# A change to a kernel

A Trainium2 kernel in raw Bass. Each change is traced through the code before it is run; then its result is given, and at the end why.

## The inputs

From the reference program:

~~~python
kernel_name = 'mk_macaron_d1_jaxref_r8_30e8dd'
_drawn_inputs = setup_inputs
def setup_inputs(seed: int=0):
    np.random.seed(seed)
    _w = jnp.asarray
    def _L0_attn_setup():
        import jax, jax.numpy as jnp
        import numpy as np
        B, T, D = (4, 256, 128)
        NUM_HEADS, HEAD_DIM = (16, 64)
        ROPE_THETA = 10000.0
        def precompute_freqs_cis(dim, max_seq_len, theta=10000.0):
            inv_freq = 1.0 / theta ** (jnp.arange(0, dim, 2, dtype=jnp.float32) / dim)
            freqs = jnp.outer(jnp.arange(max_seq_len, dtype=jnp.float32), inv_freq)
            return (jnp.cos(freqs), jnp.sin(freqs))
        def apply_rotary_emb(x, cos, sin):
            c = cos[None, None, :, :]
            s = sin[None, None, :, :]
            x1, x2 = jnp.split(x.astype(jnp.float32), 2, axis=-1)
            return jnp.concatenate([x1 * c - x2 * s, x1 * s + x2 * c], axis=-1).astype(x.dtype)
        key = jax.random.key(seed)
        ks = jax.random.split(key, 5)
        scale = 1.0 / np.sqrt(D)
        return {'x': jax.random.normal(ks[0], (B, T, D), dtype=jnp.float32), 'wq': jax.random.normal(ks[1], (NUM_HEADS * HEAD_DIM, D), dtype=jnp.float32) * scale, 'wk': jax.random.normal(ks[2], (NUM_HEADS * HEAD_DIM, D), dtype=jnp.float32) * scale, 'wv': jax.random.normal(ks[3], (NUM_HEADS * HEAD_DIM, D), dtype=jnp.float32) * scale, 'wo': jax.random.normal(ks[4], (D, NUM_HEADS * HEAD_DIM), dtype=jnp.float32) * scale}
    _L0_attn_in = _L0_attn_setup()
    def _L0_ffn_setup():
        import jax, jax.numpy as jnp
        import numpy as np
        DIM = 128
        HIDDEN = 384
        SCALE = 1.0 / 127.0
        def _dequant(w_int, dtype):
            return w_int.astype(dtype) * jnp.asarray(SCALE, dtype)
        key = jax.random.key(seed)
        k_x, k_g, k_u, k_d = jax.random.split(key, 4)
        x = jax.random.normal(k_x, (4, 256, DIM), dtype=jnp.float32)
        w_gate = jax.random.randint(k_g, (HIDDEN, DIM), -127, 128, dtype=jnp.int32)
        w_up = jax.random.randint(k_u, (HIDDEN, DIM), -127, 128, dtype=jnp.int32)
        w_down = jax.random.randint(k_d, (DIM, HIDDEN), -127, 128, dtype=jnp.int32)
        return {'x': x, 'w_gate': w_gate, 'w_up': w_up, 'w_down': w_down}
    _L0_ffn_in = _L0_ffn_setup()
    _d = {'L0_attn_x': _L0_attn_in['x'], 'L0_attn_wq': _L0_attn_in['wq'], 'L0_attn_wk': _L0_attn_in['wk'], 'L0_attn_wv': _L0_attn_in['wv'], 'L0_attn_wo': _L0_attn_in['wo'], 'L0_ffn_w_gate': _L0_ffn_in['w_gate'], 'L0_ffn_w_up': _L0_ffn_in['w_up'], 'L0_ffn_w_down': _L0_ffn_in['w_down']}
    _x0 = _d['L0_attn_x']
    _d['L0_attn_x'] = jax.random.normal(jax.random.fold_in(jax.random.key(seed), 1), (4, 1024, 128), dtype=_x0.dtype)
    del _x0
    return _d
def setup_inputs(seed=0):
    import zlib
    import numpy as np
    out = dict(_drawn_inputs(seed))
    spreads = {}
    factors = {'L0_attn_wq': 8.0, 'L0_attn_wk': 8.0, 'L0_attn_wv': 8.0, 'L0_attn_wo': 8.0}
    for name, (base, spread) in spreads.items():
        noise = np.random.default_rng([zlib.crc32(name.encode()), seed]).standard_normal(out[name].shape)
        drawn = base * np.exp(spread * noise) if base else spread * noise
        out[name] = jnp.asarray(drawn.astype(out[name].dtype))
    for name, factor in factors.items():
        out[name] = (out[name] * factor).astype(out[name].dtype)
    return out
~~~

## The kernel

This version passes the check below. Parts that the changes do not touch are left out, as marked.

~~~python
import concourse.bass as bass
from concourse import mybir
from collections import namedtuple
from contextlib import ExitStack
F32 = mybir.dt.float32
F32R = mybir.dt.float32r
BF16 = mybir.dt.bfloat16
INT32 = mybir.dt.int32
ACT = mybir.ActivationFunctionType
ALU = mybir.AluOpType
AX = mybir.AxisListType
BATCH, SEQ, DIM = 4, 1024, 128
HEADS, HEAD_DIM, HIDDEN = 16, 64, 384
# ... lines 14 to 18 left out
P = 128
CHUNK = 512
N_CHUNKS = TOKENS // CHUNK
FF_TILES = HIDDEN // P
PAIRS = HEADS // 2
ALL_PAIRS = BATCH * PAIRS
BLOCKS = SEQ // P
HALF = HEAD_DIM // 2
# ... lines 27 to 29 left out
def some(count):
    return not isinstance(count, int) or count > 0
def settle(engine):
    engine.nop(nofuse=True)
# ... lines 34 to 38 left out
def macaron_half(nc, tag, x, x_arrived, x_rest_arrived, weights, mean_of, eps_col, mem_a, mem_b, banks, xn_out,
                 x_out, stored, ahead):
    (gate_high, gate_low), (up_high, up_low), w_down = weights
    with ExitStack() as ctx:
        def sem(name):
            return ctx.enter_context(nc.semaphore(f"{tag}_{name}"))
        def sb(name, shape, dt=F32):
            return ctx.enter_context(nc.sbuf_tensor(f"{tag}_{name}", shape, dt))
# ... lines 47 to 56 left out
        high_done, low_done = sem("high_done"), sem("low_done")
# ... lines 58 to 70 left out
        def cols(c):
# ... lines 72 to 80 left out
        with nc.Block() as block:
# ... lines 82 to 295 left out
            def _(sp):
                def body(i):
                    for u in range(2):
                        c = 2 * i + u
                        if norm_b:
                            sp.wait_ge(xn_b_low_done, c + 1)
                            sp.dma_start(xn_out[:, :, cols(c)], xn_b_parts[u][:].bitcast(F32)).then_inc(stored[u], 16)
                        else:
                            sp.wait_ge(x_done, c + 1)
                            sp.dma_start(x_out[:, cols(c)], x[:, cols(c)]).then_inc(stored[u], 16)
                if norm_b:
                    for n in range(PAIRS // 2):
                        sp.wait_ge(w_low_done, n + 1)
                        for pair in (2 * n, 2 * n + 1):
                            sp.dma_start(ahead.w_out[pair], w_parts[:, pair, :, :].bitcast(F32)).then_inc(w_stored, 16)
                body(0)
                if norm_b:
                    sp.wait_ge(w_stored, 16 * PAIRS)
                    for u in range(2):
                        sp.wait_ge(stored[u], 16)
                    sp.dma_start(ahead.w_qk[:].bitcast(F32), ahead.w_out[0][:, :, 0:256]).then_inc(ahead.qk_loaded, 16)
                    sp.dma_start(ahead.w_v[:].bitcast(F32), ahead.w_out[0][:, :, 256:512]).then_inc(ahead.v_loaded, 16)
                    sp.dma_start(ahead.xn_cur[:].bitcast(F32), xn_out[:, :, 0:SEQ]).then_inc(ahead.xn_loaded, 16)
# ... lines 319 to 323 left out
def attention(nc, x, xn_dram, xn_stored, wo_pairs, ahead_of, cos, sin, tables_arrived, constants,
              probs_mem, v_stage, banks):
    ones64, tri_mask, ident, ident16, mask16 = constants
# ... lines 327 to 329 left out
    with ctx:
        def sb(name, shape, dt=F32):
            return ctx.enter_context(nc.sbuf_tensor(name, shape, dt))
# ... lines 333 to 354 stand in the diff
        probs = probs_mem[:].rearrange("p (s h c) -> p s h c", s=4, h=2)
# ... lines 356 to 388 stand in the diff
        def proj_unit(p2, u, n):
            return 12 * p2 + 8 * u + n + 1
        def v_unit(quad, n):
            return 12 * quad + 4 + n + 1
        def sums_through(p, s):
# ... lines 394 to 409 stand in the diff
                        pe.wait_ge(xn_loaded, 16 * (p2 + 1))
                freed = proj_unit(p2, u, 0 if ahead else n) - 1
                if some(freed):
                    pe.wait_ge(proj_free, freed)
                out = (ahead_banks[n] if ahead else proj_bank)[:]
                w, xs = slice(t * P, (t + 1) * P), slice(c * CHUNK, (c + 1) * CHUNK)
                nc.tensor.matmul(out, w_qk[:, 0, w], xn_cur[:, 0, xs], start=True, stop=False)
                nc.tensor.matmul(out, w_qk[:, 0, w], xn_cur[:, 1, xs], start=False, stop=False)
                nc.tensor.matmul(out, w_qk[:, 1, w], xn_cur[:, 0, xs], start=False, stop=True).then_inc(proj_full, 1)
# ... lines 419 to 445 stand in the diff
                if some(2 * NS * p + 2 * s + h - 1):
                    pe.wait_ge(probs_done, 2 * NS * p + 2 * s + h - 1)
                nc.tensor.matmul(scores[h][:, x0:], k_hh[u][h][:, j * P:(j + 1) * P], q_hl[u][h][:, q], start=True, stop=False)
                if s in DIAG:
                    nc.tensor.matmul(scores[h][:, x0:x0 + P], ident16[:], mask16[:], start=False, stop=False)
                nc.tensor.matmul(scores[h][:, x0:], k_l1[u][h][:, j * P:(j + 1) * P], q_hm[u][h][:, q], start=False,
                                 stop=True).then_inc(scores_full, 1)
            def times_v(p, u, s):
                c, j = STEPS[s]
                x0 = first_col(s)
                if j == 0:
                    if some(2 * (p - 1) + c + 1):
                        pe.wait_ge(head_done, 2 * (p - 1) + c + 1)
                pe.wait_ge(probs_done, 2 * NS * p + 2 * s + 2)
                for h in range(2):
                    last = nc.tensor.matmul(out_bank[c][HEAD_DIM * h:HEAD_DIM * (h + 1), x0:],
                                            v_cur[:, u, j, HEAD_DIM * h:HEAD_DIM * (h + 1)], probs[:, s % SLOTS, h, x0:],
                                            start=(j == 0), stop=(s == LAST[c]))
                last.then_inc(out_step, 1)
            def sum_probs(p, c):
                pe.wait_ge(sum_step, sums_through(p, LAST[c]))
# ... lines 467 to 473 stand in the diff
                if c == 0:
                    pe.wait_ge(wo_loaded[u], 16 * (i + 1))
                pe.wait_ge(head_done, 2 * p + c + 1)
                pe.wait_ge(norm_free, 4 * p + 2 * c + 1)
                nc.tensor.matmul(norm_bank[:], wo_cur[:, u, :], head_out[:, c, :], start=True, stop=True).then_inc(norm_full, 1)
            def pair(i, u, first, last):
                p = 2 * i + u
                has_prev, has_next, has_next2 = not (first and u == 0), not (last and u == 1), not last
                for s in range(NS):
# ... lines 483 to 494 stand in the diff
                        times_v(p - 1, 1 - u, s - LAG + NS)
                    if s == 2 and has_prev:
                        sum_probs(p - 1, 1)
# ... lines 498 to 525 stand in the diff
                for u in range(2):
# ... lines 527 to 531 left out
            sum_probs(ALL_PAIRS - 1, 1)
# ... lines 533 to 557 stand in the diff
                    if some(copied0):
                        act.wait_ge(v_copied[0], copied0)
                    if some(copied1):
                        act.wait_ge(v_copied[1], copied1)
                nc.scalar.activation(v_stage[:, 2 * n:2 * n + 2, :], proj_bank[:].rearrange("p (b d) -> p b d", b=2),
                                     ACT.Copy).then_inc(proj_free, 1)
# ... lines 564 to 573 left out
            def invert(p, c):
                act.wait_ge(norm_full, 4 * p + 2 * c + 1)
                if some(2 * p + c):
                    act.wait_ge(inv_done, 2 * p + c)
                nc.scalar.activation(ln_sum[:], norm_bank[:], ACT.Ln).then_inc(norm_free, 1)
                act.wait_ge(norm_free, 4 * p + 2 * c + 1)
                if some(2 * (p - 1) + c + 1):
                    act.wait_ge(head_done, 2 * (p - 1) + c + 1)
                nc.scalar.activation(inv_sum[:, c, :], ln_sum[:], ACT.Exp, scale=-1.0).then_inc(inv_done, 1)
            def pair(i, u, first, last):
                p = 2 * i + u
                has_prev, has_next2 = not (first and u == 0), not last
# ... lines 586 to 610 stand in the diff
                for u in range(2):
# ... lines 612 to 614 left out
            invert(ALL_PAIRS - 1, 1)
# ... lines 616 to 662 stand in the diff
                dve.wait_ge(out_step, NS * p + LAST[c] + 1)
                if some(4 * (p - 1) + 2 * c + 2):
                    dve.wait_ge(norm_full, 4 * (p - 1) + 2 * c + 2)
                nc.vector.tensor_tensor(head_out[:, c, :], out_bank[c][:], inv_sum[:, c, :], ALU.mult).then_inc(head_done, 1)
            def add_to_x(p, batch, c):
                dve.wait_ge(norm_full, 4 * p + 2 * c + 2)
                cols = bass.ds(batch * SEQ + c * CHUNK, CHUNK)
                nc.vector.tensor_tensor(x[:, cols], norm_bank[:], x[:, cols], ALU.add).then_inc(norm_free, 1)
            def pair(i, u, first, last):
# ... lines 672 to 709 stand in the diff
                for u in range(2):
# ... lines 711 to 713 left out
            normalise(ALL_PAIRS - 1, 1)
# ... lines 715 to 726 stand in the diff
                if (c, j) == (1, 0):
                    return
                pool.wait_ge(probs_done, 2 * NS * p + 2 * s + 2)
                if j == 0 or (c, j) == (1, 1):
                    if some(4 * (p - 1) + 2 * c + 1):
# ... lines 732 to 734 left out
                if (c, j) == (0, 0):
# ... lines 736 to 742 stand in the diff
                        last = nc.gpsimd.tensor_tensor(acc[:, x0:], probs[:, (s - 1) % SLOTS, h, x0:], new, ALU.add)
                    else:
                        last = nc.gpsimd.tensor_tensor(acc[:, x0:], acc[:, x0:], new, ALU.add)
                last.then_inc(sum_step, 1)
# ... lines 747 to 762 stand in the diff
                for u in range(2):
# ... lines 764 to 767 left out
        def _(sp):
            def load_qk(w_index):
                sp.dma_start(w_qk[:].bitcast(F32), w_split[w_index][:, :, 0:256]).then_inc(qk_loaded, 16)
            def load_v_and_xn(w_index, batch):
                sp.dma_start(w_v[:].bitcast(F32), w_split[w_index][:, :, 256:512]).then_inc(v_loaded, 16)
# ... lines 773 to 805 stand in the diff
                    load_wo(1 - u, (2 * i + u + 1) % PAIRS)
# ... lines 807 to 826 stand in the diff
                for u in range(2):
# ... lines 828 to 832 left out
def macaron(nc, x_t, w_gate_t, w_up_t, w_down_t, w_qkv, wo_pairs, cos_d, sin_d, y_t):
    xn_dram = nc.dram_tensor("xn_scratch", [P, 2, TOKENS], F32, kind="Internal").ap()
    w_split = nc.dram_tensor("w_scratch", [PAIRS, P, 2, 512], F32, kind="Internal").ap()
    ctx = ExitStack()
    with ctx:
        def sb(name, shape, dt=F32):
            return ctx.enter_context(nc.sbuf_tensor(name, shape, dt))
# ... lines 840 to 842 left out
        cos, sin = sb("cos", [P, SEQ]), sb("sin", [P, SEQ])
        split_weights = [[sb(f"w_{n}_{part}", [P, HIDDEN], F32R) for part in ("high", "low")] for n in ("gate", "up")]
        w_down = sb("w_down", [P, FF_TILES, DIM])
        mean_of, eps_col = sb("mean_of", [P, P]), sb("eps_col", [P, 1])
        ones64, tri_mask, ident = sb("ones64", [P, HEAD_DIM]), sb("tri_mask", [P, CHUNK]), sb("ident", [P, P])
# ... lines 848 to 852 left out
        def sem(name):
            return ctx.enter_context(nc.semaphore(name))
        x_arrived, x_rest_arrived, tables_arrived = sem("x_arrived"), sem("x_rest_arrived"), sem("tables_arrived")
        w_arrived, qk_loaded, v_loaded, xn_loaded = (sem(n) for n in ("w_arrived", "qk_loaded", "v_loaded", "xn_loaded"))
        first_half = ctx.enter_context(ExitStack())
        w_plain = first_half.enter_context(nc.sbuf_tensor("w_plain", [P, PAIRS, 512], F32))
        ahead = Ahead(w_plain, w_arrived, w_split, w_qk, w_v, xn_cur, qk_loaded, v_loaded, xn_loaded)
        xn_stored, x_stored = ([sem(f"{n}_stored{u}") for u in range(2)] for n in ("xn", "x"))
        with ExitStack() as setup:
# ... lines 862 to 864 left out
            constants = setup.enter_context(nc.semaphore("constants"))
            dequantised, high_done, low_done = (setup.enter_context(nc.semaphore(n)) for n in (
                "dequantised", "w_high_done", "w_low_done"))
            with nc.Block() as block:
# ... lines 869 to 881 left out
                def _(dve):
# ... lines 883 to 889 left out
                    for n in range(2):
# ... lines 891 to 893 left out
                        high, low = split_weights[n]
# ... lines 895 to 898 left out
                    nc.vector.tensor_scalar(w_down[:].rearrange("p k d -> p (k d)"), w_int[2][:], DEQUANT, None,
                                            ALU.mult).then_inc(dequantised, 1)
# ... lines 901 to 921 left out
        attention(nc, x, xn_dram, xn_stored, wo_pairs, ahead, cos, sin, tables_arrived,
                  (ones64, tri_mask, ident, ident16, mask16), shared_a, v_stage, banks)
        macaron_half(nc, "second", x, None, None, weights, mean_of, eps_col, mem_a, mem_b, banks, None, y_t,
                     x_stored, None)
def kernel(L0_attn_x, L0_attn_wq, L0_attn_wk, L0_attn_wv, L0_attn_wo, L0_ffn_w_gate, L0_ffn_w_up, L0_ffn_w_down):
    import numpy as np
    import concourse.bacc as bacc
# ... lines 929 to 935 stand in the diff
    angles = np.outer(inv_freq, np.arange(SEQ, dtype=np.float32)).astype(np.float32)
    c, s = np.cos(angles).astype(np.float32), np.sin(angles).astype(np.float32)
    arrays = {
        "x_t": np.ascontiguousarray(np.asarray(L0_attn_x).reshape(TOKENS, DIM).T),
# ... lines 940 to 951 stand in the diff
    r = run_bass_kernel_spmd(nc, [arrays], core_ids=[0])
    return np.asarray(r.results[0]["y_t"]).T.reshape(BATCH, SEQ, DIM)
~~~

## The check

Each version is built for the chip and then run in the instruction-level simulator with its race detector on. The run must end, and the outputs must be finite and agree with the reference within bounds. A version can fail by a data race, a semaphore race, a deadlock, NaN or inf, wrong values, a read of memory that it has not written, or a refusal by the build. The simulator fills memory that was never written with NaN and refuses most reads of bytes that still belong to an earlier tile.

## Change 1, to the kernel above

~~~diff
--- before.py
+++ after.py
@@ -333,22 +333,19 @@
         def sem(name):
             return ctx.enter_context(nc.semaphore(name))
         wo_cur = sb("wo_cur", [P, 2, DIM])
-        high = [[sb(f"high_{t}{u}", [P, SEQ], F32R) for t in "qk"] for u in range(2)]
-        low = [[sb(f"low_{t}{u}", [P, SEQ], F32R) for t in "qk"] for u in range(2)]
+        parts = [sb(f"parts{u}", [P, 2, 2, SEQ], F32R) for u in range(2)]
         k_hh = [[sb(f"k_hh{u}{h}", [P, SEQ], F32R) for h in range(2)] for u in range(2)]
         q_hl = [[sb(f"q_hl{u}{h}", [P, SEQ], F32R) for h in range(2)] for u in range(2)]
         k_l1 = [[sb(f"k_l1{u}{h}", [HEAD_DIM + 1, SEQ], F32R) for h in range(2)] for u in range(2)]
         q_hm = [[sb(f"q_hm{u}{h}", [HEAD_DIM + 1, SEQ], F32R) for h in range(2)] for u in range(2)]
         v_cur = sb("v_cur", [P, 2, BLOCKS, P])
-        swapped = sb("swapped", [P, CHUNK])
-        t_cos = sb("t_cos", [P, CHUNK])
-        t_sin = sb("t_sin", [P, CHUNK])
-        rotated = sb("rotated", [P, CHUNK])
+        terms = sb("terms", [P, 4, CHUNK])
+        rotated = sb("rotated", [P, 2, CHUNK])
         max_scratch = sb("max_scratch", [P, CHUNK])
-        max_left = sb("max_left", [P, 2 * BLOCKS])
-        max_all = sb("max_all", [P, 2 * BLOCKS])
-        neg_max_rows = sb("neg_max_rows", [2 * BLOCKS, P], F32R)
-        psum_p = [[sb(f"psum_p{c}{h}", [P, CHUNK]) for h in range(2)] for c in range(2)]
+        max_left = sb("max_left", [P, BLOCKS])
+        max_all = [sb(f"max_all{c}", [P, P]) for c in range(2)]
+        neg_max_rows = [sb(f"neg_max_rows{c}", [BLOCKS, P], F32R) for c in range(2)]
+        psum_p = sb("psum_p", [P, 2, 2, CHUNK])
         ln_sum = sb("ln_sum", [P, CHUNK])
         inv_sum = sb("inv_sum", [P, 2, CHUNK])
         head_out = sb("head_out", [P, 2, CHUNK])
@@ -356,33 +353,38 @@
         scores, out_bank = banks[0:2], banks[2:4]
         max_bank, proj_bank, norm_bank = banks[4:6], banks[6], banks[7]
         ahead_banks = banks[0:4]
-        swapped_of, rotated_of = (swapped, inv_sum[:, 0, :]), (rotated, inv_sum[:, 1, :])
-        t_cos_of, t_sin_of = (t_cos, head_out[:, 0, :]), (t_sin, head_out[:, 1, :])
-        ones_done = sem("ones_done")
+        terms_of = (terms[:], psum_p[:].rearrange("p c h n -> p (c h) n"))
+        rotated_of = (rotated[:], head_out[:])
+        ones_done, zeros_done = sem("ones_done"), sem("zeros_done")
         wo_loaded = [sem(f"wo_loaded{u}") for u in range(2)]
-        filled = [sem(f"filled{u}") for u in range(2)]
+        filled_qk = [[sem(f"filled_qk{u}{c}") for c in range(2)] for u in range(2)]
+        filled_low = [sem(f"filled_low{u}") for u in range(2)]
+        max_sent = [[sem(f"max_sent{u}{c}") for c in range(2)] for u in range(2)]
         v_copied = [sem(f"v_copied{u}") for u in range(2)]
         proj_full, proj_free = sem("proj_full"), sem("proj_free")
-        swap_done, rope_done, add_done = sem("swap_done"), sem("rope_done"), sem("add_done")
-        high_done, split_done = sem("high_done"), sem("split_done")
+        add_done, high_done, split_done = sem("add_done"), sem("high_done"), sem("split_done")
         max_full, max_free = sem("max_full"), sem("max_free")
         max_ready = sem("max_ready")
         scores_full, probs_done = sem("scores_full"), sem("probs_done")
         out_step, sum_step = sem("out_step"), sem("sum_step")
         norm_full, norm_free = sem("norm_full"), sem("norm_free")
-        ln_sum_done, inv_done, head_done = sem("ln_sum_done"), sem("inv_done"), sem("head_done")
+        inv_done, head_done = sem("inv_done"), sem("head_done")
         STEPS = [(0, j) for j in (0, 1, 3, 2)] + [(1, j) for j in (0, 1, 7, 2, 6, 3, 5, 4)]
         LAST = [3, 11]
         NS = len(STEPS)
         DIAG = [s for s, (c, j) in enumerate(STEPS) if j >= 4 * c]
         SUMS = [s for s, (c, j) in enumerate(STEPS) if (c, j) != (1, 0)]
-        MAX_TILES = [(h, i, c) for h in range(2) for i in range(BLOCKS) for c in range(i // 4 + 1)]
-        NT = len(MAX_TILES) + 1
-        TILES_OF_STEP = [2, 4, 2, 4, 2, 4, 2, 4, 0, 0, 0, 0]
-        FIRST_TILE = [sum(TILES_OF_STEP[:s]) for s in range(len(STEPS))]
         LAG = 2
         SLOTS = 4
-        N_FILL = 16 * 14
+        MAX_UNITS = ([(0, h, i, 0) for h in range(2) for i in range(4)] + [(0, None, None, None)] +
+                     [(1, h, i, k) for h in range(2) for i in range(4, 8) for k in range(2)] + [(1, None, None, None)])
+        NT = len(MAX_UNITS)
+        ROWS_UNIT = [8, NT - 1]
+        MAX_AHEAD = {4: (0, 1), 5: (2, 3), 6: (5, 6), 7: (8, 9), 8: (11, 12), 9: (15, 16), 10: (18, 19), 11: (22, 23)}
+        MAX_BEHIND = {5: (4,), 6: (7,), 7: (10,), 8: (13, 14), 9: (17,), 10: (20, 21), 11: (24,)}
+        N_QK, N_LOW, N_SENT = 16 * 8, 16 * 4, 16 * 2
+        PROJ_AT = {0: 0, 1: 1, 2: 2, 3: 3}
+        V_AT = {(0, 5): 0, (0, 7): 1, (0, 9): 2, (0, 11): 3}
         def first_col(s):
             c, j = STEPS[s]
             return max(0, P * (j - 4 * c))
@@ -394,16 +396,11 @@
             return len(SUMS) * p + len([t for t in SUMS if t <= s])
         def sums_before(p, s, back):
             return sums_through(p, s - back) if s >= back else sums_through(p - 1, s - back + NS)
-        PROJ_AT = {1: 0, 3: 1, 5: 2, 7: 3}
-        ROPE_AT = {s + 1: n for s, n in PROJ_AT.items()}
-        HIGH_AT = {s + 2: n for s, n in PROJ_AT.items()}
-        SPLIT_AT = {s + 3: n for s, n in PROJ_AT.items()}
-        V_AT = {(0, 9): 0, (0, 10): 1, (0, 11): 2, (1, 0): 3}
         block = ctx.enter_context(nc.Block())
         @block.tensor
         def _(pe):
             def project(p2, u, n, ahead=False):
-                t, c = divmod(n, 2)
+                c, t = divmod(n, 2)
                 if n == 0:
                     pe.wait_ge(qk_loaded, 16 * (2 * p2 + u + 1))
                     if u == 0:
@@ -419,27 +416,29 @@
             def project_v(quad, n):
                 if n == 0:
                     pe.wait_ge(v_loaded, 16 * (quad + 1))
-                if some(v_unit(quad, n) - 1):
-                    pe.wait_ge(proj_free, v_unit(quad, n) - 1)
+                pe.wait_ge(proj_free, v_unit(quad, n) - 1)
                 for b in range(2):
                     out, keys = proj_bank[:, 256 * b:256 * (b + 1)], slice((2 * n + b) * P, (2 * n + b + 1) * P)
                     nc.tensor.matmul(out, xn_cur[:, 0, keys], w_v[:, 0, :], start=True, stop=False)
                     nc.tensor.matmul(out, xn_cur[:, 0, keys], w_v[:, 1, :], start=False, stop=False)
                     last = nc.tensor.matmul(out, xn_cur[:, 1, keys], w_v[:, 0, :], start=False, stop=True)
                 last.then_inc(proj_full, 1)
-            def max_tile(p, u, k):
-                h, i, c = MAX_TILES[k]
-                w = CHUNK if c < i // 4 else P * (i % 4 + 1)
-                if some(NT * p + k - 1 + (k == 0)):
-                    pe.wait_ge(max_free, NT * p + k - 1 + (k == 0))
-                rows = slice(HEAD_DIM * h, HEAD_DIM * (h + 1))
-                nc.tensor.matmul(max_bank[k % 2][:, 0:w], high[u][0][rows, i * P:(i + 1) * P],
-                                 high[u][1][rows, c * CHUNK:c * CHUNK + w], start=True, stop=True).then_inc(max_full, 1)
-            def max_to_rows(p):
-                pe.wait_ge(max_ready, p + 1)
-                pe.wait_ge(max_free, NT * p + NT - 2)
-                nc.tensor.matmul(max_bank[0][0:2 * BLOCKS, 0:P], max_all[:], ident[:], start=True, stop=True).then_inc(max_full, 1)
-            def score(p, u, s, h):
+            def max_unit(p, i, u, k):
+                c, h, q, keys = MAX_UNITS[k]
+                if k in (0, ROWS_UNIT[0] + 1):
+                    pe.wait_ge(filled_qk[u][c], N_QK * (i + 1))
+                if k in ROWS_UNIT:
+                    pe.wait_ge(max_free, NT * p + k)
+                    if c == 1:
+                        pe.wait_ge(max_ready, p + 1)
+                    nc.tensor.transpose(max_bank[k % 2][:, 0:P], max_all[c][:], ident[:]).then_inc(max_full, 1)
+                else:
+                    if some(NT * p + k - 1):
+                        pe.wait_ge(max_free, NT * p + k - 1)
+                    w = CHUNK if keys < c else P * (q % 4 + 1)
+                    nc.tensor.matmul(max_bank[k % 2][:, 0:w], q_hl[u][h][:, q * P:(q + 1) * P],
+                                     k_hh[u][h][:, keys * CHUNK:keys * CHUNK + w], start=True, stop=True).then_inc(max_full, 1)
+            def score(p, i, u, s, h):
                 c, j = STEPS[s]
                 x0 = first_col(s)
                 q = slice(c * CHUNK + x0, (c + 1) * CHUNK)
@@ -467,7 +466,7 @@
                 if some(4 * p + 2 * c):
                     pe.wait_ge(norm_free, 4 * p + 2 * c)
                 for h in range(2):
-                    last = nc.tensor.matmul(norm_bank[HEAD_DIM * h:HEAD_DIM * (h + 1), :], ones64[:], psum_p[c][h][:],
+                    last = nc.tensor.matmul(norm_bank[HEAD_DIM * h:HEAD_DIM * (h + 1), :], ones64[:], psum_p[:, c, h, :],
                                             start=True, stop=True)
                 last.then_inc(norm_full, 1)
             def project_out(p, i, u, c):
@@ -483,12 +482,24 @@
                     if s == 0:
                         if first:
                             pe.wait_ge(ones_done, 4)
-                        pe.wait_ge(filled[u], N_FILL * (i + 1))
+                        pe.wait_ge(filled_low[u], N_LOW * (i + 1))
                         pe.wait_ge(v_copied[u], 16 * (i + 1))
-                    if s == 0 and has_next:
-                        pe.wait_ge(split_done, 4 * (p + 2))
+                        pe.wait_ge(max_sent[u][0], N_SENT * (i + 1))
+                    if s == 4:
+                        pe.wait_ge(max_sent[u][1], N_SENT * (i + 1))
                     for h in range(2):
-                        score(p, u, s, h)
+                        score(p, i, u, s, h)
+                    if s == 1 and has_prev:
+                        max_unit(p, i, u, ROWS_UNIT[1])
+                    if s in PROJ_AT and has_next2:
+                        project(i + 1, u, PROJ_AT[s])
+                    if has_next:
+                        for k in MAX_AHEAD.get(s, ()):
+                            max_unit(p + 1, i + u, 1 - u, k)
+                    if s == 4 and has_prev:
+                        project_out(p - 1, i - 1 + u, 1 - u, 1)
+                    if s == 8:
+                        project_out(p, i, u, 0)
                     if s >= LAG:
                         times_v(p, u, s - LAG)
                     elif has_prev:
@@ -498,28 +509,19 @@
                     if s == 6:
                         sum_probs(p, 0)
                     if has_next:
-                        for k in range(TILES_OF_STEP[s]):
-                            max_tile(p + 1, 1 - u, FIRST_TILE[s] + k)
-                    if s in PROJ_AT and has_next2:
-                        project(i + 1, u, PROJ_AT[s])
-                    if s == 4 and has_prev:
-                        project_out(p - 1, i - 1 + u, 1 - u, 1)
-                    if s == 8:
-                        project_out(p, i, u, 0)
+                        for k in MAX_BEHIND.get(s, ()):
+                            max_unit(p + 1, i + u, 1 - u, k)
                     if (u, s) in V_AT and has_next2:
                         project_v(i + 1, V_AT[u, s])
-                    if s == 8 and has_next:
-                        max_to_rows(p + 1)
             for n in range(4):
                 project(0, 0, n, ahead=True)
-            pe.wait_ge(split_done, 4)
-            for k in range(NT - 1):
-                max_tile(0, 0, k)
-                if k % 3 == 1 and k < 12:
-                    project_v(0, k // 3)
-                elif k % 3 == 1:
-                    project(0, 1, k // 3 - 4, ahead=True)
-            max_to_rows(0)
+            for n in range(4):
+                project_v(0, n)
+            for n in range(4):
+                project(0, 1, n, ahead=True)
+            pe.wait_ge(zeros_done, 2)
+            for k in range(NT):
+                max_unit(0, 0, 0, k)
             for u in range(2):
                 pair(0, u, True, False)
             with pe.Fori(1, ALL_PAIRS // 2 - 1) as i:
@@ -533,25 +535,18 @@
             project_out(ALL_PAIRS - 1, ALL_PAIRS // 2 - 1, 1, 1)
         @block.scalar
         def _(act):
-            def swap(p2, u, n, ahead=False):
-                act.wait_ge(proj_full, proj_unit(p2, u, n))
-                used = 4 * (2 * p2 + u) + n - ahead
-                if some(used):
-                    act.wait_ge(rope_done, used)
-                bank = ahead_banks[n] if ahead else proj_bank
-                for g in range(4):
-                    src = slice(HALF * (g ^ 1), HALF * (g ^ 1) + HALF)
-                    last = nc.scalar.activation(swapped_of[ahead and n % 2][HALF * g:HALF * (g + 1), :], bank[src, :], ACT.Copy)
-                last.then_inc(swap_done, 1)
-            def round_high(p2, u, n, ahead=False):
-                t, c = divmod(n, 2)
-                m = 4 * (2 * p2 + u) + n
-                if n == 0:
-                    if some(N_FILL * p2):
-                        act.wait_ge(filled[u], N_FILL * p2)
-                act.wait_ge(add_done, m + 1)
-                nc.scalar.activation(high[u][t][:, c * CHUNK:(c + 1) * CHUNK], rotated_of[ahead and n % 2][:],
-                                     ACT.Copy).then_inc(high_done, 1)
+            def round_high(p2, u, c, ahead=False):
+                m = 4 * (2 * p2 + u) + 2 * c
+                b = ahead and c
+                if c == 0:
+                    if some(N_QK * p2):
+                        act.wait_ge(filled_qk[u][0], N_QK * p2)
+                        act.wait_ge(filled_qk[u][1], N_QK * p2)
+                        act.wait_ge(filled_low[u], N_LOW * p2)
+                for t in range(2):
+                    act.wait_ge(add_done, m + t + 1)
+                    nc.scalar.activation(parts[u][:, 0, t, c * CHUNK:(c + 1) * CHUNK], rotated_of[b][:, t, :],
+                                         ACT.Copy).then_inc(high_done, 1)
             def keep_v(quad, n, copied0, copied1):
                 act.wait_ge(proj_full, v_unit(quad, n))
                 if n == 0:
@@ -586,25 +581,22 @@
                 for s in range(NS):
                     for h in range(2):
                         exponentials(p, s, h)
-                    if s in HIGH_AT and has_next2:
-                        round_high(i + 1, u, HIGH_AT[s])
-                    if s in PROJ_AT and has_next2:
-                        swap(i + 1, u, PROJ_AT[s])
+                    if s == 3 and has_next2:
+                        round_high(i + 1, u, 0)
+                    if s == 5 and has_next2:
+                        round_high(i + 1, u, 1)
                     if s == 2 and has_prev:
                         invert(p - 1, 1)
                     if s == 6:
                         invert(p, 0)
                     if (u, s) in V_AT and has_next2:
                         keep_v(i + 1, V_AT[u, s], 16 * (i + 1), 16 * (i + 1))
-            for u in range(2):
-                for n in range(5):
-                    if n < 4:
-                        swap(0, u, n, ahead=True)
-                    if n > 0:
-                        round_high(0, u, n - 1, ahead=True)
-                if u == 0:
-                    for n in range(4):
-                        keep_v(0, n, 0, 0)
+            for c in range(2):
+                round_high(0, 0, c, ahead=True)
+            for n in range(4):
+                keep_v(0, n, 0, 0)
+            for c in range(2):
+                round_high(0, 1, c, ahead=True)
             for u in range(2):
                 pair(0, u, True, False)
             with act.Fori(1, ALL_PAIRS // 2 - 1) as i:
@@ -616,47 +608,49 @@
         @block.vector
         def _(dve):
             def rope(p2, u, n, ahead=False):
-                c, b = n % 2, ahead and n % 2
+                c, t = divmod(n, 2)
                 m = 4 * (2 * p2 + u) + n
-                dve.wait_ge(swap_done, m + 1)
-                if some(m - ahead):
-                    dve.wait_ge(add_done, m - ahead)
+                b = ahead and c
+                cols = slice(c * CHUNK, (c + 1) * CHUNK)
+                dve.wait_ge(proj_full, proj_unit(p2, u, n))
+                used = m - t - (2 if ahead else 0)
+                if some(used):
+                    dve.wait_ge(add_done, used)
                 bank = ahead_banks[n] if ahead else proj_bank
-                nc.vector.tensor_tensor(t_cos_of[b][:], bank[:], cos[:, c * CHUNK:(c + 1) * CHUNK], ALU.mult).then_inc(proj_free, 1)
-                nc.vector.tensor_tensor(t_sin_of[b][:], swapped_of[b][:], sin[:, c * CHUNK:(c + 1) * CHUNK],
-                                        ALU.mult).then_inc(rope_done, 1)
-            def split(p2, u, n, ahead=False):
-                t, c = divmod(n, 2)
-                m = 4 * (2 * p2 + u) + n
+                by_cos, by_sin = (0, 2) if t == 0 else (3, 1)
+                nc.vector.tensor_tensor(terms_of[b][:, by_cos, :], bank[:], cos[:, cols], ALU.mult)
+                nc.vector.tensor_tensor(terms_of[b][:, by_sin, :], bank[:], sin[:, cols], ALU.mult).then_inc(proj_free, 1)
+            def split(p2, u, c, ahead=False):
+                m = 4 * (2 * p2 + u) + 2 * c
                 cols = slice(c * CHUNK, (c + 1) * CHUNK)
-                rotated = rotated_of[ahead and n % 2]
-                dve.wait_ge(high_done, m + 1)
-                nc.vector.tensor_tensor(low[u][t][:, cols], rotated[:], high[u][t][:, cols].bitcast(F32),
-                                        ALU.subtract).then_inc(split_done, 1)
+                for t in range(2):
+                    dve.wait_ge(high_done, m + t + 1)
+                    nc.vector.tensor_tensor(parts[u][:, 1, t, cols], rotated_of[ahead and c][:, t, :],
+                                            parts[u][:, 0, t, cols].bitcast(F32), ALU.subtract).then_inc(split_done, 1)
             def max_of(p, k):
-                h, i, c = MAX_TILES[k]
+                c, h, q, keys = MAX_UNITS[k]
                 dve.wait_ge(max_full, NT * p + k + 1)
-                col = slice(BLOCKS * h + i, BLOCKS * h + i + 1)
-                if c < i // 4:
+                col = slice(4 * h + q % 4, 4 * h + q % 4 + 1)
+                if keys < c:
                     nc.vector.reduce_max(max_left[:, col], max_bank[k % 2][:], AX.X).then_inc(max_free, 1)
                 else:
-                    w = P * (i % 4 + 1)
-                    if k:
+                    w = P * (q % 4 + 1)
+                    if some(NT * p + k):
                         dve.wait_ge(max_free, NT * p + k)
                     settle(dve)
                     nc.vector.tensor_tensor_reduce(out=max_scratch[:, 0:w], in0=max_bank[k % 2][:, 0:w],
                                                    in1=tri_mask[:, CHUNK - w:], scale=1.0, scalar=-3e38, op0=ALU.add,
-                                                   op1=ALU.max, accum_out=max_all[:, col]).then_inc(max_free, 1)
+                                                   op1=ALU.max, accum_out=max_all[c][:, col]).then_inc(max_free, 1)
             def join_max(p):
                 dve.wait_ge(max_free, NT * p + NT - 1)
-                both = max_all[:].rearrange("p (h i) -> p h i", h=2)[:, :, 4:]
-                left = max_left[:].rearrange("p (h i) -> p h i", h=2)[:, :, 4:]
-                nc.vector.tensor_tensor(both, both, left, ALU.max).then_inc(max_ready, 1)
-            def negate_rows(p, i, u):
-                dve.wait_ge(max_full, NT * p + NT)
-                if some(N_FILL * (i + u)):
-                    dve.wait_ge(filled[1 - u], N_FILL * (i + u))
-                nc.vector.tensor_scalar(neg_max_rows[:], max_bank[0][0:2 * BLOCKS, 0:P], -1.0, None,
+                nc.vector.tensor_tensor(max_all[1][:, 0:BLOCKS], max_all[1][:, 0:BLOCKS], max_left[:],
+                                        ALU.max).then_inc(max_ready, 1)
+            def negate_rows(p, i, u, c):
+                k = ROWS_UNIT[c]
+                dve.wait_ge(max_full, NT * p + k + 1)
+                if some(N_SENT * (i - 1 + u)):
+                    dve.wait_ge(max_sent[1 - u][c], N_SENT * (i + u))
+                nc.vector.tensor_scalar(neg_max_rows[c][:], max_bank[k % 2][0:BLOCKS, 0:P], -1.0, None,
                                         ALU.mult).then_inc(max_free, 1)
             def normalise(p, c):
                 dve.wait_ge(inv_done, 2 * p + c + 1)
@@ -672,38 +666,51 @@
                 p = 2 * i + u
                 has_prev, has_next, has_next2 = not (first and u == 0), not (last and u == 1), not last
                 for s in range(NS):
+                    if s == 1 and has_prev:
+                        join_max(p)
+                        negate_rows(p, i, u, 1)
+                    if s in PROJ_AT and has_next2:
+                        rope(i + 1, u, PROJ_AT[s])
                     if has_next:
-                        for k in range(TILES_OF_STEP[s]):
-                            max_of(p + 1, FIRST_TILE[s] + k)
-                    if s == 8 and has_next:
-                        join_max(p + 1)
-                    if s == 9 and has_next:
-                        negate_rows(p + 1, i + u, 1 - u)
+                        for k in MAX_AHEAD.get(s, ()):
+                            if k == ROWS_UNIT[0]:
+                                negate_rows(p + 1, i + u, 1 - u, 0)
+                            else:
+                                max_of(p + 1, k)
                     if s == 3 and has_prev:
                         normalise(p - 1, 1)
+                    if s == 3 and has_next2:
+                        split(i + 1, u, 0)
+                    if s == 5 and has_prev:
+                        add_to_x(p - 1, (2 * i + u - 1) // PAIRS, 1)
+                    if s == 5 and has_next2:
+                        split(i + 1, u, 1)
                     if s == 7:
                         normalise(p, 0)
-                    if s in SPLIT_AT and has_next2:
-                        split(i + 1, u, SPLIT_AT[s])
-                    if s in ROPE_AT and has_next2:
-                        rope(i + 1, u, ROPE_AT[s])
-                    if s == 5 and has_prev:
-                        add_to_x(p - 1, (2 * i + u - 1) // PAIRS, 1)
                     if s == 9:
                         add_to_x(p, i // (PAIRS // 2), 0)
+                    if has_next:
+                        for k in MAX_BEHIND.get(s, ()):
+                            max_of(p + 1, k)
             def rotate_ahead(u):
-                rope(0, u, 0, ahead=True)
-                for n in range(1, 4):
+                for n in range(4):
                     rope(0, u, n, ahead=True)
-                    split(0, u, n - 1, ahead=True)
-                split(0, u, 3, ahead=True)
+                    if n == 2:
+                        split(0, u, 0, ahead=True)
+                split(0, u, 1, ahead=True)
+            for c in range(2):
+                nc.vector.memset(max_all[c][:], 0.0).then_inc(zeros_done, 1)
             dve.wait_ge(tables_arrived, 32)
             rotate_ahead(0)
-            for k in range(NT - 1):
-                max_of(0, k)
-            join_max(0)
-            negate_rows(0, 0, 0)
             rotate_ahead(1)
+            dve.wait_ge(zeros_done, 2)
+            for k in range(NT):
+                if k == ROWS_UNIT[1]:
+                    join_max(0)
+                if k in ROWS_UNIT:
+                    negate_rows(0, 0, 0, MAX_UNITS[k][0])
+                else:
+                    max_of(0, k)
             for u in range(2):
                 pair(0, u, True, False)
             with dve.Fori(1, ALL_PAIRS // 2 - 1) as i:
@@ -715,12 +722,16 @@
             add_to_x(ALL_PAIRS - 1, BATCH - 1, 1)
         @block.gpsimd
         def _(pool):
-            def add_terms(p2, u, n, ahead=False):
-                m, b = 4 * (2 * p2 + u) + n, ahead and n % 2
-                pool.wait_ge(rope_done, m + 1)
-                if some(m - ahead):
-                    pool.wait_ge(split_done, m - ahead)
-                nc.gpsimd.tensor_tensor(rotated_of[b][:], t_cos_of[b][:], t_sin_of[b][:], ALU.add).then_inc(add_done, 1)
+            def add_terms(p2, u, c, ahead=False):
+                m, b = 4 * (2 * p2 + u) + 2 * c, ahead and c
+                for t in range(2):
+                    pool.wait_ge(proj_free, proj_unit(p2, u, 2 * c + 1))
+                    used = m + t - (3 if ahead else 1)
+                    if some(used):
+                        pool.wait_ge(split_done, used)
+                    settle(pool)
+                    nc.gpsimd.tensor_tensor(rotated_of[b][:, t, :], terms_of[b][:, 2 * t, :], terms_of[b][:, 2 * t + 1, :],
+                                            ALU.subtract if t == 0 else ALU.add).then_inc(add_done, 1)
             def add_probs(p, s):
                 c, j = STEPS[s]
                 x0 = first_col(s)
@@ -736,7 +747,7 @@
                     settle(pool)
                 for h in range(2):
                     new = probs[:, s % SLOTS, h, x0:]
-                    acc = psum_p[c][h]
+                    acc = psum_p[:, c, h, :]
                     if (c, j) == (0, 0):
                         last = nc.gpsimd.tensor_copy(acc[:, 0:P], new[:, 0:P])
                     elif j == 1:
@@ -747,16 +758,18 @@
             def pair(i, u, last):
                 p = 2 * i + u
                 for s in range(NS):
-                    if s in ROPE_AT and not last:
-                        add_terms(i + 1, u, ROPE_AT[s])
+                    if s == 2 and not last:
+                        add_terms(i + 1, u, 0)
+                    if s == 4 and not last:
+                        add_terms(i + 1, u, 1)
                     add_probs(p, s)
             for u in range(2):
                 for h in range(2):
                     nc.gpsimd.memset(k_l1[u][h][HEAD_DIM:HEAD_DIM + 1, :].bitcast(F32), 1.0).then_inc(ones_done, 1)
             pool.wait_ge(ones_done, 4)
             for u in range(2):
-                for n in range(4):
-                    add_terms(0, u, n, ahead=True)
+                for c in range(2):
+                    add_terms(0, u, c, ahead=True)
             for u in range(2):
                 pair(0, u, False)
             with pool.Fori(1, ALL_PAIRS // 2 - 1) as i:
@@ -773,33 +786,48 @@
                 sp.dma_start(xn_cur[:].bitcast(F32), xn_dram[:, :, bass.ds(batch * SEQ, SEQ)]).then_inc(xn_loaded, 16)
             def load_wo(u, w_index):
                 sp.dma_start(wo_cur[:, u, :], wo_pairs[w_index]).then_inc(wo_loaded[u], 16)
-            def fill(p, u):
-                (qh, kh), (ql, kl) = high[u], low[u]
+            def rows_of(u, head, part, cols):
+                rows = slice(HALF * head, HALF * (head + 1))
+                return parts[u][rows, part, :, cols].bitcast(F32)
+            def fill_qk(u, c):
+                cols = slice(c * CHUNK, (c + 1) * CHUNK)
+                for h in range(2):
+                    for part in range(2):
+                        to = slice(HEAD_DIM * part, HEAD_DIM * (part + 1))
+                        sp.dma_start(q_hl[u][h][to, cols].bitcast(F32), rows_of(u, h, part, cols)).then_inc(filled_qk[u][c], 16)
+                        sp.dma_start(k_hh[u][h][to, cols].bitcast(F32), rows_of(u, 2 + h, 0, cols)).then_inc(filled_qk[u][c], 16)
+            def fill_low(u):
+                cols = slice(0, SEQ)
+                for h in range(2):
+                    sp.dma_start(k_l1[u][h][0:HEAD_DIM, :].bitcast(F32), rows_of(u, 2 + h, 1, cols)).then_inc(filled_low[u], 16)
+                    sp.dma_start(q_hm[u][h][0:HEAD_DIM, :].bitcast(F32), rows_of(u, h, 0, cols)).then_inc(filled_low[u], 16)
+            def may_fill(p):
                 sp.wait_ge(split_done, 4 * p + 4)
                 settle(sp)
                 if some(2 * NS * (p - 1)):
                     sp.wait_ge(scores_full, 2 * NS * (p - 1))
-                for h in range(2):
-                    rows = slice(HEAD_DIM * h, HEAD_DIM * (h + 1))
-                    for dst, src in ((k_hh[u][h][0:HEAD_DIM, :], kh), (k_hh[u][h][HEAD_DIM:P, :], kh),
-                                     (q_hl[u][h][0:HEAD_DIM, :], qh), (q_hl[u][h][HEAD_DIM:P, :], ql),
-                                     (k_l1[u][h][0:HEAD_DIM, :], kl), (q_hm[u][h][0:HEAD_DIM, :], qh)):
-                        sp.dma_start(dst.bitcast(F32), src[rows, :].bitcast(F32)).then_inc(filled[u], 16)
             def copy_v(p, quad, u):
                 sp.wait_ge(proj_free, v_unit(quad, 3))
                 settle(sp)
                 if some(NS * (p - 1)):
                     sp.wait_ge(out_step, NS * (p - 1))
                 sp.dma_start(v_cur[:, u, :, :], v_stage[:, :, u * P:(u + 1) * P]).then_inc(v_copied[u], 16)
-            def send_max(p, u):
-                sp.wait_ge(max_free, NT * (p + 1))
+            def send_max(p, u, c):
+                sp.wait_ge(max_free, NT * p + ROWS_UNIT[c] + 1)
                 for h in range(2):
-                    sp.dma_start(q_hm[u][h][HEAD_DIM:HEAD_DIM + 1, :].bitcast(F32),
-                                 neg_max_rows[BLOCKS * h:BLOCKS * (h + 1), :].bitcast(F32)).then_inc(filled[u], 16)
+                    sp.dma_start(q_hm[u][h][HEAD_DIM:HEAD_DIM + 1, c * CHUNK:(c + 1) * CHUNK].bitcast(F32),
+                                 neg_max_rows[c][4 * h:4 * (h + 1), :].bitcast(F32)).then_inc(max_sent[u][c], 16)
             def pair(i, u, first, last):
                 p = 2 * i + u
-                if not (last and u == 1):
-                    fill(p + 1, 1 - u)
+                has_next = not (last and u == 1)
+                if has_next:
+                    may_fill(p + 1)
+                    fill_qk(1 - u, 0)
+                if not (first and u == 0):
+                    send_max(p, u, 1)
+                if has_next:
+                    fill_qk(1 - u, 1)
+                    fill_low(1 - u)
                     copy_v(p + 1, i + u, 1 - u)
                     if not (first and u == 0):
                         sp.wait_ge(norm_full, 4 * (p - 1) + 4)
@@ -807,20 +835,24 @@
                     if not (last or (last is None and u == 1)):
                         sp.wait_ge(proj_full, proj_unit(i + 1, u, 3))
                         load_qk((2 * i + u + 3) % PAIRS)
-                    send_max(p + 1, 1 - u)
                     if u == 1 and not (last or last is None):
                         load_v_and_xn((2 * i + 4) % PAIRS, (2 * i + 4) // PAIRS)
+                    send_max(p + 1, 1 - u, 0)
             load_wo(0, 0)
             sp.wait_ge(proj_full, proj_unit(0, 0, 3))
             load_qk(1)
-            fill(0, 0)
+            may_fill(0)
+            for c in range(2):
+                fill_qk(0, c)
+            fill_low(0)
             copy_v(0, 0, 0)
-            send_max(0, 0)
             for u in range(2):
                 sp.wait_ge(xn_stored[u], 16 * N_CHUNKS // 2)
             sp.wait_ge(proj_full, proj_unit(0, 1, 3))
             load_qk(2)
             load_v_and_xn(2, 0)
+            for c in range(2):
+                send_max(0, 0, c)
             for u in range(2):
                 pair(0, u, True, False)
             with sp.Fori(1, ALL_PAIRS // 2 - 2) as i:
@@ -929,7 +961,8 @@
     from concourse.bass_utils import run_bass_kernel_spmd
     def per_pair(w, heads):
         return np.asarray(w).reshape(-1, heads * HEAD_DIM, DIM).transpose(0, 2, 1)
-    wq, wk = per_pair(L0_attn_wq, 2), per_pair(L0_attn_wk, 2)
+    wq, wk = (np.asarray(w).reshape(PAIRS, 2, 2, HALF, DIM) for w in (L0_attn_wq, L0_attn_wk))
+    wqk = np.stack([wq, wk], axis=1).transpose(0, 5, 3, 1, 2, 4).reshape(PAIRS, DIM, 4 * HEAD_DIM)
     wv = np.repeat(per_pair(L0_attn_wv, 4), 2, axis=0)
     w_down = np.asarray(L0_ffn_w_down).T.reshape(FF_TILES, P, DIM).transpose(1, 0, 2).reshape(P, HIDDEN)
     inv_freq = (np.float32(1.0) / np.float32(ROPE_THETA) ** (np.arange(0, HEAD_DIM, 2, dtype=np.float32) / np.float32(HEAD_DIM)))
@@ -940,12 +973,12 @@
         "w_gate_t": np.ascontiguousarray(np.asarray(L0_ffn_w_gate).T),
         "w_up_t": np.ascontiguousarray(np.asarray(L0_ffn_w_up).T),
         "w_down_t": np.ascontiguousarray(w_down),
-        "w_qkv": np.ascontiguousarray(np.concatenate([wq, wk, wv], axis=2).transpose(1, 0, 2)),
+        "w_qkv": np.ascontiguousarray(np.concatenate([wqk, wv], axis=2).transpose(1, 0, 2)),
         "wo_pairs": np.ascontiguousarray(np.asarray(L0_attn_wo).T.reshape(PAIRS, P, DIM)),
         "cos_d": np.ascontiguousarray(np.concatenate([c, c, c, c])),
-        "sin_d": np.ascontiguousarray(np.concatenate([-s, s, -s, s])),
+        "sin_d": np.ascontiguousarray(np.concatenate([s, s, s, s])),
     }
-    nc = bacc.Bacc("TRN2", target_bir_lowering=False, num_devices=1)
+    nc = bacc.Bacc("TRN2", target_bir_lowering=False, num_devices=1, dynamic_dma_scratch_size=1024)
     args = [nc.dram_tensor(n, a.shape, mybir.dt.from_np(a.dtype), kind="ExternalInput").ap() for n, a in arrays.items()]
     y_t = nc.dram_tensor("y_t", [P, TOKENS], F32, kind="ExternalOutput").ap()
     macaron(nc, *args, y_t)
~~~

### Trace

1. Hunks in order.
 - Buffers: `high`/`low` become `parts[u]` [P,2,2,SEQ]; the swap and rope temporaries become `terms` [P,4,512] and `rotated` [P,2,512]. `max_all` and `neg_max_rows` are split per chunk, and `psum_p` becomes one tensor.
 - Semaphores: `filled` becomes `filled_qk`, `filled_low` and `max_sent`; `zeros_done` is new; the swap and rope ones go.
 - Tables: `MAX_UNITS`, `ROWS_UNIT`, `MAX_AHEAD`, `MAX_BEHIND`, `PROJ_AT`, `V_AT`.
 - PE: unit order `c, t = divmod(n, 2)`, `max_unit` with transposes, a new step order.
 - ACT: no swap; `round_high` per chunk. DVE: rope reads PSUM twice. Pool: `add_terms` per chunk. SP: split fills and sends.
 - Host: weight order, sine signs, DMA scratch 1024.

2. Space. `parts` is 2×16384 bytes, equal to `high` plus `low`. `terms` and `rotated` take 12288 against 8192. `max_all` goes 64 to 1024, `neg_max_rows` 512 to 1024, `max_left` 64 to 32. Growth is 5536 bytes per partition, and `dynamic_dma_scratch_size=1024` evidently pays for it. The full total cannot be formed because other allocations are left out. Semaphores grow by 6 (11 added, 5 removed).

3. Arithmetic of the rotation. The host transpose gives columns (half, q/k, head, 32), so t is the half and 128 rows hold q0,q1,k0,k1. For t=0 the products go to terms 0 (cos) and 2 (sin); for t=1 to 3 (cos) and 1 (sin). Pool forms `terms[0]-terms[1]` = x1c−x2s and `terms[2]+terms[3]` = x1s+x2c. Sine is now all positive, as this needs.

4. Fill layout. `rows_of` is [32,2,cols] going to [64,cols], so destination row 2r+t holds half t of element r. q and k, high and low, all use this order, so dot products are unchanged. Is a shape mismatch legal? The old `send_max` already moved [8,128] into [1,1024]. Neither written SBUF pattern steps partitions in a later dimension; how the builder balances them is not printed.

5. Unit count: 8+1+16+1 = 26, rows at 8 and 25. Steps 4..11 give 0-1, 2-4, 5-7, 8-10, 11-14, 15-17, 18-21, 22-24; unit 25 runs at step 1 of the next pair. DVE takes the same sequence. Ordinary units wait `NT * p + k - 1`, which frees unit k−2 in the same bank; 26 is even, so parity holds across pairs. Unit 8 waits for all eight column maxima; unit 25 also for `max_ready`.

6. Transpose operands: `max_all[c]` is [P,P] F32, `ident` F32, output F32. Only columns 0..7 are filled by maxima. Could NaN enter? The memsets increment `zeros_done`, which both PE and DVE await before use. Rows 0..7 are 4h+q%4, matching `neg_max_rows[c][4 * h:4 * (h + 1), :]`.

7. The guard in `negate_rows` looks off: it tests `N_SENT * (i - 1 + u)` but waits for `N_SENT * (i + u)`. For p=1 (i=0,u=1) the test is 0, so the wait is skipped although pair 0's DMA read `neg_max_rows`. The chunk 0 write needs `max_full` of pair 1's unit 8, issued by PE at step 7 of pair 0, after PE awaited `max_sent[u][0]` at step 0. Chunk 1 needs unit 25 in pair 1, after PE awaited `max_sent[0][1]` at step 4. For p=2, chunk 0, PE awaited `max_sent[1][0]` at step 0 of pair 1. Inside the Fori, i is symbolic and the wait is made. The skipped waits are redundant.

8. Rope hazards. Steady: `used = m - t` is every `add_done` of earlier chunks, so single-buffer `terms` is free. Ahead: two buffers, m−t−2; for u=1,c=0 this is 2, the earlier chunk in buffer 0. Pool waits `proj_free` for unit 2c+1; the cosine product carries no increment, but the sine product behind it on DVE does, and the Trainium skill gives VectorE a strict FIFO queue. `split_done` m+t−1 (ahead m+t−3) names exactly the earlier reader of `rotated[:, t]`.

9. Borrowed buffers. Ahead buffer 1 is `psum_p` and `head_out`. Pair 0 scores await `max_sent`, hence DVE maxima, which follow `rotate_ahead(1)` and its last splits. Thus `add_probs` and `normalise` come after every borrowed read. PE's second ahead projection waits `proj_free` ≥ 8, so banks 0..3 are free.

10. Parts and fills. `round_high` awaits both `filled_qk` and `filled_low` of the former pair: 8×16 per chunk and 4×16, matching the loops. `may_fill(p+1)` awaits `scores_full` 24p, all of pair p−1, the former readers of that set. Max units now also read `q_hl`/`k_hh`, but PE issued those before that pair's scores.

11. Semaphore mixing. `proj_free` is raised by DVE and ACT, but V unit n awaits all earlier units on PE, so the streams do not overlap. Orders are units 1–4, V 5–8, 9–12 in preamble and loop, matching `proj_unit` and `v_unit`. DMA waits use full totals, and later fills follow the waiting readers through `split_done` and `scores_full`.

12. Deadlock, middle pair. Step 0: DVE ropes unit 0. Step 1: join, PE unit 25, negate, then PE projection 1 and its rope. Step 2: PE projection 2 needs rope 1; rope 2 needs pool's chunk 0 sums, issued after probabilities 0 and 1. Step 3: split 0 needs ACT after exponentials 3. Pool's chunk 1 needs rope 3 and split 0; DVE split 1 at step 5 follows ACT step 5, whose scores precede max units 2 and 3 on PE. `project_out` at step 8 needs `normalise` at DVE step 7, which precedes unit 10; unit 12 needs unit 10 freed, and DVE does that at the end of step 7. No cycle.

13. SP order. Pair p: fill chunk 0, send chunk 1 maxima (ready at step 1), fill the rest, copy V, then loads, then `send_max(p + 1, 1 - u, 0)` after unit 8 at step 7. PE needs `filled_qk` at steps 4 and 7. `keep_v` at step 5 needs the V copy, which needs nothing later than `out_step` through step 1. In the preamble both sends follow the loads; nothing there needs those sends. The last pair still sends chunk 1, since only `first and u == 0` excludes it.

14. Weighing: every suspicion traced closes. The riskiest new access is the DVE overwrite of `neg_max_rows` without its own wait in pairs 1 and 2, closed by `pe.wait_ge(max_sent[u][0], ...)` for chunk 0 and `pe.wait_ge(max_sent[u][1], ...)` for chunk 1, ahead of the transposes. The remaining doubts are unseen space and the fill shapes. The forecast is a pass.

Verdict before the run: it passes the check (chance of passing: 77 in 100).

### Result

The version passed the check. It also gave the right result on a Trainium2 chip.

## Why change 1 passed

A near version deadlocked:

~~~text
DeadlockException: Deadlock detected!
simulate(): machine quiescent with 52 timeline(s) still parked — deadlock:
  core 0 I-1031: parked on SemWait { wait: SyncWait { sync_type: semaphore, id: 162, ant_name: Some("proj_free"), wait_mode: sem_ge_imm, wait_value: Some(4), wait_reg: None }, receive_overhead_ns: 29 }
  core 0 I-1050: parked on Device
~~~

From that version to this one:

~~~diff
--- before.py
+++ after.py
@@ -363,6 +363,5 @@
         v_copied = [sem(f"v_copied{u}") for u in range(2)]
         proj_full, proj_free = sem("proj_full"), sem("proj_free")
-        rope_done, add_done = sem("rope_done"), sem("add_done")
-        high_done, split_done = sem("high_done"), sem("split_done")
+        add_done, high_done, split_done = sem("add_done"), sem("high_done"), sem("split_done")
         max_full, max_free = sem("max_full"), sem("max_free")
         max_ready = sem("max_ready")
@@ -370,5 +369,5 @@
         out_step, sum_step = sem("out_step"), sem("sum_step")
         norm_full, norm_free = sem("norm_full"), sem("norm_free")
-        ln_sum_done, inv_done, head_done = sem("ln_sum_done"), sem("inv_done"), sem("head_done")
+        inv_done, head_done = sem("inv_done"), sem("head_done")
         STEPS = [(0, j) for j in (0, 1, 3, 2)] + [(1, j) for j in (0, 1, 7, 2, 6, 3, 5, 4)]
         LAST = [3, 11]
@@ -621,5 +620,5 @@
                 by_cos, by_sin = (0, 2) if t == 0 else (3, 1)
                 nc.vector.tensor_tensor(terms_of[b][:, by_cos, :], bank[:], cos[:, cols], ALU.mult)
-                nc.vector.tensor_tensor(terms_of[b][:, by_sin, :], bank[:], sin[:, cols], ALU.mult).then_inc(rope_done, 1)
+                nc.vector.tensor_tensor(terms_of[b][:, by_sin, :], bank[:], sin[:, cols], ALU.mult).then_inc(proj_free, 1)
             def split(p2, u, c, ahead=False):
                 m = 4 * (2 * p2 + u) + 2 * c
@@ -727,6 +726,6 @@
                 m, b = 4 * (2 * p2 + u) + 2 * c, ahead and c
                 for t in range(2):
-                    pool.wait_ge(rope_done, m + 2)
-                    used = m + t - (2 if ahead else 0)
+                    pool.wait_ge(proj_free, proj_unit(p2, u, 2 * c + 1))
+                    used = m + t - (3 if ahead else 1)
                     if some(used):
                         pool.wait_ge(split_done, used)
~~~

The change could most easily have broken at the handoff of the projection banks. With the swap removed, `rope` is the only consumer of the q/k projections, so its second product, `.then_inc(proj_free, 1)`, must tell PE that the bank is free.

In the near version that product incremented `rope_done`, and none of the shown `rope` lines raised `proj_free`. The first four ahead projections need no `proj_free` wait. `project_v(0, 0)` then waits `v_unit(0, 0) - 1` = 4, but `keep_v` can add to `proj_free` only after PE has issued a V unit. The message's `proj_free` with `wait_value: Some(4)` matches; The message names no engine, but no other printed wait of the near version asks `proj_free` for 4, so I-1031 is that PE wait.

The Pool hunk guards a second cycle (not run). The near `used = m + t` makes the second add after the ahead ones (m = 8, t = 1, in pair 0, before the Fori) wait for split 9. `rope` for unit 2 waits for add 10 ahead of that split on DVE. The passing `m + t - 1` asks only for split 8, which DVE has issued before; it follows split 6, the last reader of `rotated[:, 1]`, and from m = 10 on the count names the last reader itself.

The rule comes from the code: a count that is awaited needs an increment that can run before the waiter.

The trace in hindsight. The forecast was right. Step 8 decided it: it put the `proj_free` increment on the sine product and matched the `split_done` counts to the earlier reader; steps 11 and 12 then checked unit order and cycles. No step's conclusion is false, but step 8's "exactly" is too strong at m = 8: there the counts name splits 7 and 8, which read `head_out`, while the earlier readers of `rotated` were splits 5 and 6, so the wait is stricter than needed and still safe. Step 8 leaned on VectorE order without the Trainium skill's warning that the drain is no visibility fence; here Pool waits for the following op's completion, and the page says one intervening op removes the stale read it measured. Step 2's "evidently pays for it" is a guess, since other allocations are left out, and step 4 left the builder's balancing open. The pass settles both space and fill shapes, and the chip result supports the handoff on hardware.

To carry over. When a stage that consumed a shared bank is removed, recount for each awaited semaphore which instruction still increments it, and check that a reuse wait names the previous reader and not the current chunk's own later step.
